# A change to a kernel

A Trainium2 kernel in raw Bass for eight cores. Each change is traced through the code before it is run; then its result is given, and at the end why.

## The inputs

The reference program's inputs, by name, type and shape, before any split over the cores:

~~~text
x: float32 [16, 128, 256]
ctx_2048: float32 [16, 128, 256]
mask_1x1x2048x2048_if1: int32 [1, 1, 256, 256]
mask_BxS2_bk0: bool [16, 128]
L0_attn_slope_rate: float32 [16, 1, 1]
L0_attn_w_qkv: float32 [6144, 256]
L0_attn_w_gate: float32 [2048, 256]
L0_attn_w_out: float32 [256, 2048]
L0_attn_norm_w: float32 [2048]
L0_xattn_wq: float32 [128, 128]
L0_xattn_bq: float32 [128]
L0_xattn_wk: float32 [128, 128]
L0_xattn_bk: float32 [128]
L0_xattn_wv: float32 [128, 128]
L0_xattn_bv: float32 [128]
L0_xattn_wo: float32 [128, 128]
L0_xattn_bo: float32 [128]
L0_ffn_gate_w: float32 [8, 256]
L0_ffn_shared_wg: float32 [352, 256]
L0_ffn_shared_wu: float32 [352, 256]
L0_ffn_shared_wd: float32 [256, 352]
L0_ffn_exp_wg: float32 [8, 176, 256]
L0_ffn_exp_wu: float32 [8, 176, 256]
L0_ffn_exp_wd: float32 [8, 256, 176]
L1_attn_Wq: float32 [256, 2048]
L1_attn_Wk: float32 [256, 1024]
L1_attn_Wv: float32 [256, 1024]
L1_attn_Wg: float32 [256, 8]
L1_attn_Wc: float32 [2048, 256]
L1_attn_bc: float32 [256]
L1_xattn_wq: float32 [256, 2048]
L1_xattn_wk: float32 [256, 512]
L1_xattn_wv: float32 [256, 512]
L1_xattn_wo: float32 [2048, 256]
L1_xattn_wk_ctx: float32 [256, 512]
L1_xattn_wv_ctx: float32 [256, 512]
L1_xattn_q_norm_w: float32 [128]
L1_xattn_k_norm_w: float32 [128]
L1_ffn_W_router: float32 [256, 8]
L1_ffn_W_gate: float32 [256, 688]
L1_ffn_W_up: float32 [256, 688]
L1_ffn_W_down: float32 [688, 256]
L1_ffn_sA_gate: float32 [256, 8]
L1_ffn_sB_gate: float32 [8, 688]
L1_ffn_sA_up: float32 [256, 8]
L1_ffn_sB_up: float32 [8, 688]
L1_ffn_sA_down: float32 [688, 8]
L1_ffn_sB_down: float32 [8, 256]
L1_ffn_A_gate: float32 [8, 256, 8]
L1_ffn_B_gate: float32 [8, 8, 688]
L1_ffn_A_up: float32 [8, 256, 8]
L1_ffn_B_up: float32 [8, 8, 688]
L1_ffn_A_down: float32 [8, 688, 8]
L1_ffn_B_down: float32 [8, 8, 256]
L1_ffn_expert_bias: float32 [8]
L2_attn_Wq: float32 [256, 32, 64]
L2_attn_bq: float32 [32, 64]
L2_attn_Wk: float32 [256, 8, 64]
L2_attn_bk: float32 [8, 64]
L2_attn_Wv: float32 [256, 8, 64]
L2_attn_bv: float32 [8, 64]
L2_attn_Wo: float32 [32, 64, 256]
L2_attn_bo: float32 [256]
L2_attn_sinks: float32 [32]
L2_ffn_A: float32 [8, 64, 256]
L2_ffn_Bw: float32 [8, 256, 64]
L2_ffn_Wg: float32 [8, 256]
L3_attn_Ws: float32 [256, 32]
L3_attn_Wa: float32 [256, 32]
L3_attn_Wo: float32 [256, 256]
L3_attn_bo: float32 [256]
L3_ffn_gate_w: float32 [16, 256]
L3_ffn_w1: float32 [16, 352, 256]
L3_ffn_w2: float32 [16, 256, 176]
L3_ffn_shared_w1: float32 [704, 256]
L3_ffn_shared_w2: float32 [256, 352]
~~~

## The kernel

This version passes the check below. Parts that the changes do not touch are left out, as marked.

~~~python
from contextlib import ExitStack
import concourse.bass as bass
import numpy as np
from concourse import mybir
F32 = mybir.dt.float32
F32R = mybir.dt.float32r
I32 = mybir.dt.int32
U8 = mybir.dt.uint8
ALU = mybir.AluOpType
ACT = mybir.ActivationFunctionType
AX = mybir.AxisListType.X
P = 128
B = 2
D = 256
KD = D // P
N = B * P
# ... lines 17 to 33 left out
class Core:
    def __init__(self, nc, ctx, dram):
# ... lines 36 to 41 left out
        self.bank = [ctx.enter_context(nc.psum_tensor(f"bank{i}", [P, 512], F32)) for i in range(8)]
        self.bank_n = [b[:, 0:N] for b in self.bank]
# ... lines 44 to 55 left out
        self.ident = self.constant("ident")
    def sb(self, name, shape, dt=F32, ctx=None):
        return (ctx or self.ctx).enter_context(self.nc.sbuf_tensor(name, shape, dt))
    def sem(self, name):
        self.sems_used += 1
        return self.shared_sems[self.sems_used - 1]
# ... lines 62 to 69 left out
    def weights(self, name):
        base = WEIGHT_BASE.get(name, 0)
        out = {}
        for part, lo, hi in WEIGHT_PARTS[name]:
            out[part] = self.arena[:, base + lo:base + hi]
        return out
    def load(self, eng, name):
# ... lines 77 to 79 left out
        if name == "L0a":
            first = width - HEAD_PAIRS * PAIR_SIZE + 6 * P
            pieces = [(self.first_loaded, first), (self.pair_loaded[0], PAIR_SIZE - 6 * P)]
            lo = 0
            for loaded, size in pieces + [(self.pair_loaded[r], PAIR_SIZE) for r in range(1, HEAD_PAIRS)]:
                eng.dma_start(self.arena[:, base + lo:base + lo + size], self.dram["w_L0a"][:, lo:lo + size]).then_inc(loaded, 16)
                lo += size
            return
        eng.dma_start(self.arena[:, base:base + width], self.dram[f"w_{name}"]).then_inc(self.weights_loaded[name], 16)
    def work(self, name):
        return self.carver(self.arena, *WORK[name])
    def exact_work(self):
        return self.carver(self.exact_parts, 0, EXACT_SIZE)
    def carver(self, area, lo, hi):
        taken = [lo]
        def carve(*shape):
            size = int(np.prod(shape))
            a = area[:, taken[0]:taken[0] + size]
            taken[0] += size
            assert taken[0] <= hi, (taken[0], hi)
            if len(shape) == 2:
                return a.rearrange("p (a b) -> p a b", a=shape[0])
            if len(shape) == 3:
# ... lines 103 to 114 stand in the diff
    return a.bitcast(F32R)
# ... lines 116 to 122 stand in the diff
        s["stats_done"], s["mv_done"], s["rstd_done"], s["xn_done"], s["turned"], s["features_done"])
    turned_bank = [core.bank[b][:, 0:D].rearrange("p (k t) -> p k t", k=KD) for b in range(B)]
    of_sequence = lambda a, b: a[:, :, b * P:(b + 1) * P]
    def vector(dve):
        nc.vector.memset(half, -0.5)
        dve.wait_ge(core.x_loaded, 16)
        nc.vector.bn_stats(stats[:, 0, :], core.x[:, 0, :]).then_inc(stats_done, 1)
        for b in range(B):
            dve.wait_ge(stats_done, b + 1)
            nc.vector.bn_aggr(mv[:, b, :], stats[:, b, :]).then_inc(mv_done, 1)
            if b + 1 < B:
                nc.vector.bn_stats(stats[:, b + 1, :], core.x[:, b + 1, :]).then_inc(stats_done, 1)
            dve.wait_ge(mv_done, b + 1)
            nc.vector.tensor_scalar(rstd[:, b:b + 1], mv[:, b, 1:2], LN_EPS, None, ALU.add).then_inc(s["eps_done"], 1)
        for b in range(B):
            dve.wait_ge(rstd_done, b + 1)
# ... lines 139 to 144 stand in the diff
                nc.vector.tensor_tensor(exact(of_sequence(s["xl"], b)), turned_bank[b], of_sequence(s["xh"], b),
                                        ALU.subtract).then_inc(features_done, 1)
    def gpsimd(pool):
        for b in range(B):
            pool.wait_ge(s["eps_done"], b + 1)
            nc.gpsimd.tensor_tensor(rstd[:, b:b + 1], rstd[:, b:b + 1], half[:, b:b + 1], ALU.pow).then_inc(rstd_done, 1)
    def tensor(pe):
        pe.wait_ge(core.const_loaded, 16)
        keep_clock(core)
        for b in range(B):
            pe.wait_ge(xn_done, b + 1)
            for k in range(KD):
                last = nc.tensor.transpose(turned_bank[b][:, k, :], xn[:, b, k * P:(k + 1) * P], core.ident)
            last.then_inc(turned, 1)
    def scalar(act):
        for b in range(B):
            act.wait_ge(turned, b + 1)
            if "xh" in s:
                nc.scalar.activation(exact(of_sequence(s["xh"], b)), turned_bank[b], ACT.Copy).then_inc(s["xh_done"], 1)
            else:
                nc.scalar.activation(core.xnT[:, :, b, :], turned_bank[b], ACT.Copy).then_inc(features_done, 1)
    return vector, gpsimd, tensor, scalar
def norm_state(core, name, carve, turn_to_features=True, exact_carve=None):
    names = ["stats_done", "mv_done", "eps_done", "rstd_done", "xn_done", "turned", "features_done"]
    s = {n: core.sem(f"{name}_{n}") for n in names + (["xh_done"] if exact_carve else [])}
# ... lines 170 to 177 left out
class SplitWeights:
    def __init__(self, core, name, weights, exact_carve):
        self.nc, self.weights, self.width = core.nc, weights, weights.shape[1] // KD
        self.high, self.low = exact_carve(KD * self.width), exact_carve(KD * self.width)
        self.high_done, self.done = core.sem(f"{name}_high_done"), core.sem(f"{name}_split_done")
    def split(self, dve):
        self.nc.vector.tensor_copy(exact(self.high), self.weights).then_inc(self.high_done, 1)
        dve.wait_ge(self.high_done, 1)
        self.nc.vector.tensor_tensor(exact(self.low), self.weights, self.high, ALU.subtract).then_inc(self.done, 1)
    def multiply(self, pe, out, s):
        pe.wait_ge(self.done, 1)
        columns = lambda part, k: exact(part[:, k * self.width:(k + 1) * self.width])
# ... lines 190 to 199 left out
                last = self.nc.tensor.matmul(out[:, b, :], exact(s["xl"])[:, k, b * P:(b + 1) * P], columns(self.high, k),
                                             start=False, stop=(k == KD - 1), skip_group_check=True)
        return last
def lightning_attention(core):
# ... lines 204 to 208 left out
    QKG, V = 3 * KD * P, KD * 2 * P
    AT = {"qkg0": (0, QKG), "v": (QKG, QKG + V), "qkg1": (QKG + V, 2 * QKG + V), "out": (2 * QKG + V, 2 * QKG + 2 * V)}
    SLOTS = 2
    block = core.sublayer()
    sem = lambda name: core.sem(f"L0a_{name}")
    carve, exact_carve = core.work("L0a"), core.exact_work()
    s = norm_state(core, "L0a", carve, exact_carve=exact_carve)
    xh, xl = exact(s["xh"]), exact(s["xl"])
    wh, wl = exact_carve(SLOTS, 2 * QKG + 2 * V), exact_carve(SLOTS, 2 * QKG + 2 * V)
# ... lines 218 to 223 left out
    q_bank, k_bank, _, g_bank, s_bank, o_bank = core.bank_n[0:6]
    v_bank, y_bank = core.bank[2][:, :], core.bank[6][:, :]
    def high(r, part):
        lo, hi = AT[part]
        return exact(wh[:, r % SLOTS, lo:hi])
    def low(r, part):
# ... lines 230 to 232 left out
    wh_done, wl_qkg_done, wl_vo_done = sem("wh_done"), sem("wl_qkg_done"), sem("wl_vo_done")
    q_made, k_made, v_made, g_made = sem("q_made"), sem("k_made"), sem("v_made"), sem("g_made")
# ... lines 235 to 238 left out
    ssq_made, msq_done, rms_done, y_made = sem("ssq_made"), sem("msq_done"), sem("rms_done"), sem("y_made")
    n_vector, n_gpsimd, n_tensor, n_scalar = normalise(core, s)
    over_tokens = lambda a: a.rearrange("p (b t) -> p b t", b=B)
    @block.gpsimd
    def _(pool):
        nc.gpsimd.memset(zeros, 0.0)
        n_gpsimd(pool)
        def rest(r, part):
            pool.wait_ge(wh_done, 4 * r + (2 if part == "v" else 4))
            lo, hi = AT[part]
            nc.gpsimd.tensor_tensor(low(r, part), pairs[:, r, lo:hi], wh[:, r % SLOTS, lo:hi],
                                    ALU.subtract).then_inc(wl_vo_done, 1)
# ... lines 251 to 284 left out
        for step in range(H + 2):
# ... lines 286 to 381 left out
        for step in range(H + 1):
# ... lines 383 to 415 left out
        def rest(h):
            lo, hi = AT[f"qkg{h % 2}"]
            dve.wait_ge(wh_done, 4 * (h // 2) + (1 if h % 2 == 0 else 3))
            nc.vector.tensor_tensor(low(h // 2, f"qkg{h % 2}"), pairs[:, h // 2, lo:hi], wh[:, h // 2 % SLOTS, lo:hi],
                                    ALU.subtract).then_inc(wl_qkg_done, 1)
# ... lines 421 to 449 left out
def channel_cross_attention(core):
# ... lines 451 to 453 left out
    SM, PT = 6, 12
# ... lines 455 to 458 left out
    SCALE = 1.0 / float(np.sqrt(np.float32(C)))
    w = core.weights("L0x")
    block = core.sublayer()
    sem = lambda name: core.sem(f"L0x_{name}")
    carve = core.work("L0x")
# ... lines 464 to 467 left out
    exact_carve = core.exact_work()
# ... lines 469 to 479 left out
    bank = core.bank
# ... lines 481 to 494 left out
    inverted, oT_done, y_made, y_added = sem("inverted"), sem("oT_done"), sem("y_made"), sem("y_added")
    n_vector, n_gpsimd, _, _ = normalise(core, s, tokens=q_all)
    both = lambda a: a.rearrange("p b d -> p (b d)")
# ... lines 498 to 522 left out
    def _(pe):
# ... lines 524 to 565 left out
        for step in range(made_at(SEQS - 1) + 6):
# ... lines 567 to 598 left out
            if step >= O_LAG and (step - O_LAG) % 2 == 0 and step <= made_at(SEQS - 1):
# ... lines 600 to 606 left out
                for kh in range(2):
                    for g in range(4):
                        left = v_one[:, m % 2, kh, 32 * g:32 * g + 32] if part == 0 else v_mask(n)
# ... lines 610 to 620 left out
    def _(act):
        act.wait_ge(core.weights_loaded["L0x"], 16)
        for i in range(B):
            act.wait_ge(proj_made, i + 1)
            bias = w["bk"] if i == 0 else w["bq"]
# ... lines 626 to 639 left out
        for step in range(UNITS + PT_LAG):
# ... lines 641 to 653 left out
            if step < UNITS:
# ... lines 655 to 658 left out
                for half in range(2):
                    last = nc.scalar.activation(probs[:, u % SM, half * D:(half + 1) * D],
                                                sm[:, u % SM, half * D:(half + 1) * D], ACT.Exp,
                                                bias=peak_neg[:, u % SM, half:half + 1], scale=-1.0)
                last.then_inc(exp_done, 1)
    @block.vector
    def _(dve):
# ... lines 666 to 687 left out
        for j in range(B // 2):
            dve.wait_ge(v_made, j + 1)
            nc.vector.tensor_tensor(v_all[:, 2 * j:2 * j + 2, :].rearrange("p b (h c) -> p (b h) c", h=2),
                                    t_bank[1][:, :].rearrange("p (a c) -> p a c", a=4), bv, ALU.add).then_inc(v_done, 1)
# ... lines 692 to 699 left out
        def add_to_x(i):
            dve.wait_ge(y_made, i + 1)
            xb = core.x[:, i, :]
            nc.vector.scalar_tensor_tensor(out=xb, in0=o_bank[i][:, 0:D], scalar=w["bo"], in1=xb,
                                           op0=ALU.add, op1=ALU.add).then_inc(y_added if i < SEQS - 1 else core.sublayer_done, 1)
        for step in range(made_at(SEQS - 1) + 8):
# ... lines 706 to 711 left out
            if 1 <= step <= UNITS:
                u = step - 1
                dve.wait_ge(masked, u + 1)
                for half in range(2):
                    part = sm[:, u % SM, half * D:(half + 1) * D]
                    last = nc.vector.tensor_tensor_reduce(out=part, in0=part, in1=fill[:, half * D:(half + 1) * D],
                                                          scale=1.0, scalar=3e38, op0=ALU.add, op1=ALU.min,
                                                          accum_out=peak_neg[:, u % SM, half:half + 1])
                last.then_inc(peak_done, 1)
            for i in range(SEQS):
                if step in (made_at(i) + 1, made_at(i) + 2):
                    invert_sums(i, step - made_at(i) - 1)
                if step == made_at(i) + 3:
                    normalise_heads(i)
                if step == made_at(i) + 7:
# ... lines 727 to 738 stand in the diff
        sem("logits_made"), sem("scored"), sem("route_step"), sem("share_done"), sem("share_turned"), sem("shareT_done"))
    logits = logits_bank[:, 0:B * E].rearrange("p (b e) -> p b e", b=B)
    gate_split = SplitWeights(core, name, gate, exact_carve)
    def logits_tensor(pe):
        gate_split.multiply(pe, logits, s).then_inc(logits_made, 1)
# ... lines 744 to 751 stand in the diff
            act.wait_ge(logits_made, 1)
            nc.scalar.activation(score, logits, ACT.Sigmoid).then_inc(scored, 1)
        else:
            act.wait_ge(step_done, 3)
# ... lines 756 to 762 stand in the diff
            done[0] += 1
# ... lines 764 to 810 stand in the diff
        step(nc.vector.tensor_copy(exact(share_parts[:, :, 0:R]), share))
        nc.vector.tensor_tensor(exact(share_parts[:, :, R:2 * R]), share, share_parts[:, :, 0:R],
                                ALU.subtract).then_inc(share_done, 1)
    return shareT, shareT_done, gate_split, (vector, logits_tensor, share_tensor, score_scalar, share_scalar)
# ... lines 815 to 845 stand in the diff
            core.load(sp, what)
# ... lines 847 to 890 stand in the diff
                out = y_bank[:, j * D:(j + 1) * D]
                nc.tensor.matmul(out, exact(hh[:, i % 2, tokens]), high, start=(i == 0 and j == 0), stop=False,
                                 skip_group_check=True)
                nc.tensor.matmul(out, exact(hh[:, i % 2, tokens]), low, start=False, stop=False, skip_group_check=True)
# ... lines 895 to 905 stand in the diff
            if i == 0:
                act.wait_ge(core.weights_loaded[name], 16)
# ... lines 908 to 978 stand in the diff
        last.then_inc(core.sublayer_done, 1)
def experts_0(core):
    experts(core, "L0f", 8, 2, "sigmoid", 14, 11, scale=2.5, floor=1e-20)
def experts_2(core):
    experts(core, "L2f", 8, 1, "softmax", 4, 4, gated=False, scale=4.0)
def experts_3(core):
    experts(core, "L3f", 16, 6, "softmax", 25, 22)
LOADS = {"L0f": ["L1a"], "L1x": ["L1f"], "L1f": ["L2a"], "L2a": ["L2f", "L3a"], "L2x": ["L3f"], "L2f": [], "L3a": [],
         "L3x": ["L3sel"], "L3f": []}
def power_attention(core):
    nc, HQ, HK, OFFSET, EPS = core.nc, 16, 8, 6.906768, 1e-6
    SCALE = 1.0 / 128 ** 0.5
    w = core.weights("L1a")
# ... lines 992 to 995 left out
    C_SLOTS = 3
    block = core.sublayer()
    sem = lambda n: core.sem(f"L1a_{n}")
    carve, exact_carve = core.work("L1a"), core.exact_work()
    s = norm_state(core, "L1a", carve, exact_carve=exact_carve)
    xh, xl = exact(s["xh"]), exact(s["xl"])
# ... lines 1002 to 1011 left out
    on_bank, y_bank, v_bank = core.bank[4:6], (core.bank[2][:, :], core.bank[6][:, :]), core.bank[7][:, :]
# ... lines 1013 to 1015 left out
    causalT, ones = core.constant("causalT"), core.constant("ones")
    over_t = lambda m: m.unsqueeze(1).to_broadcast([P, B, P])
    by_token = lambda m: m.rearrange("p (j t) -> p j t", j=B)
    g_made, gate_step, exp0_done, soft_done, log_done, cum_made, cum_done = (
        sem("g_made"), sem("gate_step"), sem("exp0_done"), sem("soft_done"), sem("log_done"), sem("cum_made"), sem("cum_done"))
# ... lines 1021 to 1028 left out
    zh_done, zl_done, y_made, x_step = sem("zh_done"), sem("zl_done"), sem("y_made"), sem("x_step")
    n_vector, n_gpsimd, n_tensor, n_scalar = normalise(core, s)
# ... lines 1031 to 1051 left out
        for step in range(HQ + 2):
# ... lines 1053 to 1060 left out
    def _(pe):
# ... lines 1062 to 1074 left out
        for step in range(HQ + 4):
# ... lines 1076 to 1105 left out
            if step < HQ and step % 4 == 1:
# ... lines 1107 to 1111 left out
                high, low = (exact(part[:, r % 2, :]).rearrange("p (k n) -> p k n", k=KD) for part in (v_high, v_low))
# ... lines 1113 to 1170 left out
        nc.scalar.activation(soft, soft, ACT.Ln, bias=1.0).then_inc(soft_done, 1)
        round_v(0)
        for step in range(HQ + 2):
# ... lines 1174 to 1247 left out
        for step in range(HQ + 4):
# ... lines 1249 to 1303 left out
    sem = lambda n: core.sem(f"L1x_{n}")
    carve = core.work("L1x")
# ... lines 1306 to 1310 left out
    sums = carve(2, 24)
    qT, kT, v = carve(2, 16, P), carve(2, 4, 2 * P), carve(2, 2, 512)
    sm, probs, pT, oT = s["xn"].rearrange("p (a b) d -> p a (b d)", a=2), carve(2, 512), carve(2, 512), carve(2, 256)
    peak, peak_neg, total = carve(2, 2), carve(2, 2), carve(2, 2)
# ... lines 1315 to 1317 left out
    p_bank, x_bank, s_bank, t_bank, o_bank, y_bank = (
        core.bank[0:2], core.bank[2], core.bank[3], core.bank[4], core.bank[5], core.bank[6:8])
# ... lines 1320 to 1328 left out
    p_turned, pT_done, o_made, oT_done, y_made = (
        sem("p_turned"), sem("pT_done"), sem("o_made"), sem("oT_done"), sem("y_made"))
    n_vector, n_gpsimd, n_tensor, n_scalar = normalise(core, s)
# ... lines 1332 to 1340 left out
        for step in range(LEAD + NU):
# ... lines 1342 to 1378 left out
        for step in range(STEPS):
# ... lines 1380 to 1447 left out
        for step in range(LEAD + NU + LAG_O):
# ... lines 1449 to 1502 left out
        for step in range(LEAD + NU):
# ... lines 1504 to 1557 left out
def sink_attention(core):
# ... lines 1559 to 1571 left out
    SM = 3
    block = core.sublayer()
    sem = lambda n: core.sem(f"L2a_{n}")
    carve = core.work("L2a")
# ... lines 1576 to 1580 left out
    peak, sinks, sink_part, total = carve(2, 8), carve(32), carve(2, 8), carve(2, 8)
    p_bank, x_bank, s_bank, t_bank, o_bank, y_bank = (
        core.bank[0], core.bank[1], core.bank[2:4], core.bank[4:6], core.bank[6], core.bank[7])
# ... lines 1584 to 1590 left out
    p_turned, pT_done, o_made, oT_done, y_made, y_read, bias_added = (
        sem("p_turned"), sem("pT_done"), sem("o_made"), sem("oT_done"), sem("y_made"), sem("y_read"), sem("bias_added"))
    n_vector, n_gpsimd, n_tensor, n_scalar = normalise(core, s)
# ... lines 1594 to 1601 left out
        for step in range(STEPS):
# ... lines 1603 to 1620 left out
        for step in range(STEPS):
# ... lines 1622 to 1688 left out
        for step in range(STEPS):
# ... lines 1690 to 1713 left out
    def _(dve):
# ... lines 1715 to 1733 left out
        for step in range(STEPS):
            if step < NP:
# ... lines 1736 to 1739 left out
                else:
                    r = ROPES.index(n)
                    bias = w["bk"] if kind == "k" else w["bq"][:, 512 * int(kind[1]):512 * int(kind[1]) + 512]
# ... lines 1743 to 1777 left out
            if step == SLOT[3]:
                dve.wait_ge(s["xn_done"], B)
                nc.vector.tensor_tensor(core.x[:, :, :], core.x[:, :, :], w["bo"].unsqueeze(1).to_broadcast([P, B, D]), ALU.add).then_inc(bias_added, 1)
# ... lines 1781 to 1783 left out
def lora_experts(core):
    nc, CH, R = core.nc, 6, 72
    w = core.weights("L1f")
    IN, DOWN = 2 * KD * P, D + R
    W, SLOTS, ROUTES = IN + DOWN, 4, 9
    chunk_w = w["chunks"].rearrange("p (c f) -> p c f", c=CH)
    block = core.sublayer()
    sem = lambda n: core.sem(f"L1f_{n}")
    carve, exact_carve = core.work("L1f"), core.exact_work()
    s = norm_state(core, "L1f", carve, exact_carve=exact_carve)
    xh, xl = exact(s["xh"]), exact(s["xl"])
# ... lines 1795 to 1801 stand in the diff
    factor, low_gate, low_up, low_down = (carve(N)[0:R, :] for _ in range(4))
    silu, h = carve(2, N), carve(2, N)
    g_bank, u_bank, y_bank = core.bank_n[0:2], core.bank_n[2:4], core.bank[6]
    a_bank, b_bank, factor_bank = (core.bank_n[n][0:R, :] for n in (4, 5, 6))
    select_done, wh_done, wl_done, ah_done, al_done = (
        sem("select_done"), sem("wh_done"), sem("wl_done"), sem("ah_done"), sem("al_done"))
    low_made, factor_made, chunk_down, low_down_made = sem("low_made"), sem("factor_made"), sem("chunk_down"), sem("low_down_made")
    factor_done, low_done, low_down_done = sem("factor_done"), sem("low_done"), sem("low_down_done")
    g_made, u_made, silu_done, h_done = sem("g_made"), sem("u_made"), sem("silu_done"), sem("h_done")
    hh_done, hl_done, y_made = sem("hh_done"), sem("hl_done"), sem("y_made")
    n_vector, n_gpsimd, n_tensor, n_scalar = normalise(core, s)
    @block.sync
    def _(sp):
        for what in LOADS["L1f"]:
            core.load(sp, what)
    @block.gpsimd
    def _(pool):
        n_gpsimd(pool)
        def rest(c):
            pool.wait_ge(wh_done, c + 1)
            nc.gpsimd.tensor_tensor(exact(wl[:, c % SLOTS, :]), chunk_w[:, c, :], wh[:, c % SLOTS, :], ALU.subtract).then_inc(wl_done, 1)
        rest(0)
        pool.wait_ge(ah_done, 1)
        nc.gpsimd.tensor_tensor(exact(al), w["a_in"], ah, ALU.subtract).then_inc(al_done, 1)
# ... lines 1826 to 1828 left out
    def _(pe):
        def three_passes(bank, high, low, stop, width=P):
# ... lines 1831 to 1837 left out
        def wide(c):
            if c >= 2:
                pe.wait_ge(h_done, c - 1)
            pe.wait_ge(wl_done, c + 1)
# ... lines 1842 to 1844 left out
        def low_rank(c):
            columns = slice(c * P, (c + 1) * P)
            nc.tensor.matmul(g_bank[c % 2], w["b_gate"][0:R, columns], low_gate, start=False, stop=True).then_inc(g_made, 1)
            nc.tensor.matmul(u_bank[c % 2], w["b_up"][0:R, columns], low_up, start=False, stop=True).then_inc(u_made, 1)
        def down(c):
            pe.wait_ge(hh_done, c + 1)
            pe.wait_ge(hl_done, c + 1)
            high, low = exact(wh[:, c % SLOTS, IN:W]), exact(wl[:, c % SLOTS, IN:W])
            h_high, h_low = exact(hh[:, c % 2, :]), exact(hl[:, c % 2, :])
            nc.tensor.matmul(a_bank, high[:, D:DOWN], h_high, start=(c == 0), stop=False)
            nc.tensor.matmul(a_bank, low[:, D:DOWN], h_high, start=False, stop=False)
            last = nc.tensor.matmul(a_bank, high[:, D:DOWN], h_low, start=False, stop=(c == CH - 1))
            if c == CH - 1:
                last.then_inc(low_down_made, 1)
            for j in range(B):
                tokens, out = slice(j * P, (j + 1) * P), y_bank[:, j * D:(j + 1) * D]
                nc.tensor.matmul(out, h_high[:, tokens], high[:, 0:D], start=(c == 0 and j == 0), stop=False, skip_group_check=True)
                nc.tensor.matmul(out, h_high[:, tokens], low[:, 0:D], start=False, stop=False, skip_group_check=True)
                last = nc.tensor.matmul(out, h_low[:, tokens], high[:, 0:D], start=False, stop=False, skip_group_check=True)
            last.then_inc(chunk_down, 1)
        n_tensor(pe)
        logits_tensor(pe)
        wide(0)
        pe.wait_ge(al_done, 1)
        for bank, at in ((a_bank, 0), (b_bank, KD * R)):
            last = three_passes(bank, exact(ah[:, at:at + KD * R]), exact(al[:, at:at + KD * R]), stop=True, width=R)
        last.then_inc(low_made, 1)
        wide(1)
# ... lines 1873 to 1879 stand in the diff
                low_rank(c)
            if 1 <= c < CH - 1:
                wide(c + 1)
            if c >= 1:
                down(c - 1)
        pe.wait_ge(low_down_done, 1)
        for j in range(B):
            last = nc.tensor.matmul(y_bank[:, j * D:(j + 1) * D], low_down[:, j * P:(j + 1) * P],
                                    w["b_down"][0:R, :], start=False, stop=True, skip_group_check=True)
        last.then_inc(y_made, 1)
    @block.scalar
    def _(act):
        def round_chunk(c):
            if c >= SLOTS:
                act.wait_ge(chunk_down, c - SLOTS + 1)
            nc.scalar.activation(exact(wh[:, c % SLOTS, :]), chunk_w[:, c, :], ACT.Copy).then_inc(wh_done, 1)
        act.wait_ge(core.weights_loaded["L1f"], 16)
        round_chunk(0)
# ... lines 1898 to 1904 stand in the diff
        act.wait_ge(factor_made, 1)
        nc.scalar.copy(factor, factor_bank).then_inc(factor_done, 1)
        for c in range(CH + 1):
            if c < CH:
                act.wait_ge(g_made, c + 1)
                if c >= 2:
                    act.wait_ge(h_done, c - 1)
                nc.scalar.activation(silu[:, c % 2, :], g_bank[c % 2], ACT.Silu).then_inc(silu_done, 1)
            if c >= 1:
                act.wait_ge(h_done, c)
                if c >= 3:
                    act.wait_ge(chunk_down, c - 2)
                nc.scalar.activation(exact(hh[:, (c - 1) % 2, :]), h[:, (c - 1) % 2, :], ACT.Copy).then_inc(hh_done, 1)
# ... lines 1918 to 1920 left out
    def _(dve):
        dve.wait_ge(core.weights_loaded["L1f"], 16)
        gate_split.split(dve)
        n_vector(dve)
        for _ in r_vector(dve):
# ... lines 1926 to 1930 left out
        for c in range(CH + 1):
            if c < CH:
                dve.wait_ge(silu_done, c + 1)
                dve.wait_ge(u_made, c + 1)
                if c >= 2:
                    dve.wait_ge(hl_done, c - 1)
                nc.vector.tensor_tensor(h[:, c % 2, :], u_bank[c % 2], silu[:, c % 2, :], ALU.mult).then_inc(h_done, 1)
            if c >= 1:
                dve.wait_ge(hh_done, c)
# ... lines 1940 to 1947 left out
def token_attention(core, name):
    nc = core.nc
    own = name == "L3a"
    SCALE = 1.0 / float(np.sqrt(32)) if own else 1.0 / 16
    w = core.weights(name)
    block = core.sublayer()
    sem = lambda n: core.sem(f"{name}_{n}")
    carve = core.work(name)
    s = norm_state(core, name, carve)
    sm, pT = carve(B, P), carve(B, P)
    peak, total = carve(B), carve(B)
    s_bank, v_bank, t_bank, y_bank = core.bank[0:2], core.bank[2:4], core.bank[4:6], core.bank[6:8]
# ... lines 1960 to 1968 left out
    inverted, p_done, p_turned, pT_done, y_made, b_added = (
        sem("inverted"), sem("p_done"), sem("p_turned"), sem("pT_done"), sem("y_made"), sem("b_added"))
    n_vector, n_gpsimd, n_tensor, n_scalar = normalise(core, s)
# ... lines 1972 to 2079 left out
def column_cross_attention(core):
    nc = core.nc
    SCALE = 1.0 / 16
    block = core.sublayer()
    sem = lambda n: core.sem(f"L3x_{n}")
    carve = core.work("L3x")
# ... lines 2086 to 2088 left out
    peak, total = carve(B, 2), carve(B, 2)
    s_bank, y_bank = core.bank[2:4], core.bank[4:6]
    scores_made, peak_done, peak_negated, exp_done = sem("scores_made"), sem("peak_done"), sem("peak_negated"), sem("exp_done")
    inverted, p_done, y_made = sem("inverted"), sem("p_done"), sem("y_made")
    n_vector, n_gpsimd, _, _ = normalise(core, s, tokens=xn)
# ... lines 2094 to 2216 left out
def arrays_of(i):
    T = np.transpose
# ... lines 2219 to 2236 left out
    hidden = lambda e, sh, f: rows(wide(np.concatenate([T(e.reshape(-1, D)), T(sh)], 1), f)).reshape(P, KD, -1, P)
    down = lambda e, sh: rows(np.concatenate([e.transpose(0, 2, 1).reshape(-1, D), T(sh)], 0)).reshape(P, -1, D)
# ... lines 2239 to 2281 left out
    rank = lambda a, sh: np.concatenate([a.transpose(1, 0, 2).reshape(a.shape[1], -1), sh], 1)
# ... lines 2283 to 2301 left out
        core = Core(nc, ctx, dram)
# ... lines 2303 to 2310 left out
        for first, end in zip(PARTS, (*PARTS[1:], len(core.sublayers))):
# ... lines 2312 to 2345 left out
    shared = arrays_of(inputs)
# ... lines 2347 to 2356 left out
~~~

## The check

Each version is built for the chip and then run in the instruction-level simulator with its race detector on. The run must end, and the outputs must be finite and agree with the reference within bounds. A version can fail by a data race, a semaphore race, a deadlock, NaN or inf, wrong values, a read of memory that it has not written, or a refusal by the build. The simulator fills memory that was never written with NaN and refuses most reads of bytes that still belong to an earlier tile.

## Change 1, to the kernel above

~~~diff
--- before.py
+++ after.py
@@ -103,12 +103,12 @@
                 return a.rearrange("p (a b c) -> p a b c", a=shape[0], b=shape[1])
             return a
         return carve
-ARENA = 37212
+ARENA = 37167
 WORK = {"L0a": (0, 9000), "L0x": (0, 22300), "L0f": (0, 9000), "L1a": (0, 9000), "L1x": (0, 17250), "L1f": (24500, ARENA),
         "L2a": (17200, 33690), "L2x": (0, 4600), "L2f": (0, 4600), "L3a": (0, 4600), "L3x": (0, 4600), "L3f": (0, 4600)}
-WEIGHT_BASE = {"L0a": 9000, "L0x": 34521, "L0f": 22300, "L1a": 9000, "L1x": 24500, "L1f": 17250, "L2a": 3600,
+WEIGHT_BASE = {"L0a": 9000, "L0x": 34476, "L0f": 22300, "L1a": 9000, "L1x": 24500, "L1f": 17250, "L2a": 3600,
                "L2f": 33690, "L3a": 36270, "L3f": 4600, "L3sel": 24000}
-EXACT_SIZE = 12288
+EXACT_SIZE = 12352
 HEAD_PAIRS = 8
 PAIR_SIZE = 10 * D
 def exact(a):
@@ -116,7 +116,7 @@
 def keep_clock(core):
     for _ in range(WARM):
         core.nc.tensor.matmul(core.bank[1][:, D:D + P], core.ident, core.ident, start=True, stop=True)
-def normalise(core, s, tokens=None):
+def normalise(core, s, tokens=None, before_low=None):
     nc = core.nc
     mv, rstd, half, xn, stats = s["mv"], s["rstd"], s["half"], s["xn"], s["stats"]
     stats_done, mv_done, rstd_done, xn_done, turned, features_done = (
@@ -139,6 +139,8 @@
             out = xn[:, b, :] if tokens is None else tokens[:, b, :]
             nc.vector.tensor_scalar(out, core.x[:, b, :], mv[:, b, 0:1], rstd[:, b:b + 1],
                                     ALU.subtract, ALU.mult).then_inc(xn_done, 1)
+        if before_low is not None:
+            before_low(dve)
         if "xl" in s:
             for b in range(B):
                 dve.wait_ge(s["xh_done"], b + 1)
@@ -727,12 +729,13 @@
                     add_to_x(i)
 def router(core, name, E, top, kind, s, gate, carve, exact_carve, bias=None, scale=1.0, floor=0.0, ones=0):
     nc = core.nc
+    R, KEPT = E + ones, E + 8 - top
+    BLANK, TAKEN = -2e38, -3e38
     logits_bank, turn_bank = core.bank[7][:, 0:N], core.bank[7][:, N:2 * N]
-    R = E + ones
-    score, chosen_by, rank, total = carve(B, E), carve(B, E), carve(B, E), carve(B)
-    share = carve(B, R)
-    share_parts, shareT = exact_carve(B, 2 * R), exact_carve(N)
-    ahead = carve(B * E * (E + 1))
+    of_psum = lambda at, n: core.bank[7][:, at:at + B * n].rearrange("p (b n) -> p b n", b=B)
+    score, left, kept, share, sums = of_psum(32, E), of_psum(64, KEPT), of_psum(112, E), of_psum(144, R), core.bank[7][:, 178:178 + B]
+    listed, best, total = carve(B, KEPT), carve(B, 8), carve(B)
+    share_parts, shareT = exact_carve(B, P), exact_carve(N)
     assert kind == "sigmoid" or scale == 2.0 ** round(np.log2(scale))
     sem = lambda n: core.sem(f"{name}_{n}")
     logits_made, scored, step_done, share_done, share_turned, shareT_done = (
@@ -744,8 +747,7 @@
     def share_tensor(pe):
         pe.wait_ge(share_done, 1)
         for b in range(B):
-            last = nc.tensor.matmul(turn_bank[0:2 * R, b * P:(b + 1) * P], share_parts[:, b, :], core.ident,
-                                    start=True, stop=True)
+            last = nc.tensor.transpose(turn_bank[:, b * P:(b + 1) * P], share_parts[:, b, :], core.ident)
         last.then_inc(share_turned, 1)
     def score_scalar(act):
         if kind == "sigmoid":
@@ -756,7 +758,7 @@
             nc.scalar.activation(score, score, ACT.Exp).then_inc(scored, 1)
     def share_scalar(act):
         act.wait_ge(share_turned, 1)
-        nc.scalar.copy(exact(shareT[0:2 * R, :]), turn_bank[0:2 * R, :]).then_inc(shareT_done, 1)
+        nc.scalar.copy(exact(shareT[:, :]), turn_bank).then_inc(shareT_done, 1)
     def vector(dve):
         done = [0]
         def step(instruction):
@@ -764,47 +766,47 @@
             instruction.then_inc(step_done, 1)
             dve.wait_ge(step_done, done[0])
         each = lambda a: a.unsqueeze(2).to_broadcast([P, B, E])
-        step(nc.vector.memset(ahead, 0.0))
+        nc.vector.memset(listed[:, :, E:KEPT], BLANK)
+        step(nc.vector.memset(share_parts, 0.0))
         if kind == "softmax":
             dve.wait_ge(logits_made, 1)
             step(nc.vector.tensor_reduce(total, logits, AX, ALU.max))
             step(nc.vector.tensor_tensor(score, logits, each(total), ALU.subtract))
             dve.wait_ge(scored, 1)
-            step(nc.vector.tensor_reduce(total, score, AX, ALU.add))
-            step(nc.vector.reciprocal(total, total))
-            step(nc.vector.scalar_tensor_tensor(out=score, in0=score, scalar=scale, in1=each(total), op0=ALU.mult, op1=ALU.mult))
-        dve.wait_ge(scored, 1)
-        by = score
-        if bias is not None:
-            step(nc.vector.tensor_tensor(chosen_by, score, bias.unsqueeze(1).to_broadcast([P, B, E]), ALU.add))
-            by = chosen_by
+            step(nc.vector.tensor_reduce(sums, score, AX, ALU.add))
+            step(nc.vector.reciprocal(total, sums))
+            step(nc.vector.scalar_tensor_tensor(out=listed[:, :, 0:E], in0=score, scalar=scale, in1=each(total),
+                                                op0=ALU.mult, op1=ALU.mult))
+        else:
+            dve.wait_ge(scored, 1)
+            if bias is not None:
+                step(nc.vector.tensor_tensor(listed[:, :, 0:E], score, bias.unsqueeze(1).to_broadcast([P, B, E]), ALU.add))
+            else:
+                step(nc.vector.tensor_copy(listed[:, :, 0:E], score))
         yield
-        h = E // 2
-        while h:
-            lower, upper = (by.rearrange("p b (k n) -> p (b k) n", n=2 * h)[:, :, at:at + h] for at in (0, h))
-            blocks = ahead.rearrange("p (m r) -> p m r", r=2 * h * (E + 1))
-            against = lambda rows, columns: blocks[:, :, rows * E:(rows + h) * E].rearrange(
-                "p m (i f) -> p m i f", f=E)[:, :, :, columns:columns + h]
-            shape = [P, B * E // (2 * h), h, h]
-            along_rows = lambda v: v.unsqueeze(3).to_broadcast(shape)
-            along_columns = lambda v: v.unsqueeze(2).to_broadcast(shape)
-            nc.vector.tensor_tensor(against(h, 0), along_columns(lower), along_rows(upper), ALU.is_ge)
-            last = nc.vector.tensor_tensor(against(0, h), along_columns(upper), along_rows(lower), ALU.is_gt)
-            h //= 2
+        for b in range(B):
+            last = nc.vector.max(best[:, b, :], listed[:, b, 0:E])
         step(last)
-        step(nc.vector.tensor_reduce(rank, ahead.rearrange("p (b r) -> p b r", b=B)[:, :, 0:E * E].rearrange(
-            "p b (e f) -> p b e f", f=E), AX, ALU.add))
+        step(nc.vector.memset(best[:, :, top:8], BLANK))
+        for b in range(B):
+            last = nc.vector.match_replace(left[:, b, :], best[:, b, :], listed[:, b, :], TAKEN)
+        step(last)
         yield
         if kind == "sigmoid":
-            step(nc.vector.scalar_tensor_tensor(out=score, in0=rank, scalar=float(top), in1=score, op0=ALU.is_lt, op1=ALU.mult))
-            step(nc.vector.tensor_reduce(total, score, AX, ALU.add))
-            step(nc.vector.tensor_scalar(total, total, floor, None, ALU.add))
-            step(nc.vector.reciprocal(total, total))
-            last = nc.vector.scalar_tensor_tensor(out=share[:, :, 0:E], in0=score, scalar=scale, in1=each(total),
+            value = listed[:, :, 0:E]
+            if bias is not None:
+                value = carve(B, E)
+                step(nc.vector.tensor_copy(value, score))
+            step(nc.vector.scalar_tensor_tensor(out=kept, in0=left[:, :, 0:E], scalar=TAKEN, in1=value,
+                                                op0=ALU.is_equal, op1=ALU.mult))
+            step(nc.vector.tensor_reduce(sums, kept, AX, ALU.add))
+            step(nc.vector.tensor_scalar(sums, sums, floor, None, ALU.add))
+            step(nc.vector.reciprocal(total, sums))
+            last = nc.vector.scalar_tensor_tensor(out=share[:, :, 0:E], in0=kept, scalar=scale, in1=each(total),
                                                   op0=ALU.mult, op1=ALU.mult)
         else:
-            last = nc.vector.scalar_tensor_tensor(out=share[:, :, 0:E], in0=rank, scalar=float(top), in1=score,
-                                                  op0=ALU.is_lt, op1=ALU.mult)
+            last = nc.vector.scalar_tensor_tensor(out=share[:, :, 0:E], in0=left[:, :, 0:E], scalar=TAKEN,
+                                                  in1=listed[:, :, 0:E], op0=ALU.is_equal, op1=ALU.mult)
         if ones:
             last = nc.vector.memset(share[:, :, E:R], scale)
         step(last)
@@ -815,31 +817,39 @@
 def experts(core, name, E, top, kind, chunks, routed, gated=True, **how):
     nc = core.nc
     w = core.weights(name)
-    PARTS_IN = 2 * KD if gated else KD
-    IN = PARTS_IN * P
+    GATES = 2 if gated else 1
+    IN = GATES * KD * P
     W = IN + D
     chunk_w = w["chunks"].rearrange("p (c f) -> p c f", c=chunks)
-    select_loaded = (w["select"] if "select" in w else core.weights("L3sel")["select"])[0:2 * E, :]
+    select_loaded = w["select"] if "select" in w else core.weights("L3sel")["select"]
     order = list(range(routed, chunks)) + list(range(routed))
     shared = chunks - routed
     SLOTS, LOW_SLOTS, LAG = 5, 4, 2
+    DEEP = 2 if gated else 4
+    assert shared or chunks <= DEEP
     block = core.sublayer()
     sem = lambda n: core.sem(f"{name}_{n}")
     carve, exact_carve = core.work(name), core.exact_work()
     s = norm_state(core, name, carve, exact_carve=exact_carve)
     xh, xl = exact(s["xh"]), exact(s["xl"])
     wh, wl = exact_carve(SLOTS, W), exact_carve(LOW_SLOTS, W)
-    select = exact(exact_carve(routed * P)[0:2 * E, :])
-    first, partly, h = (carve(2, N) for _ in range(3))
+    select = exact(exact_carve(routed * P))
+    first, partly = carve(DEEP, N), carve(2, N)
     hh, hl = exact_carve(2, N), exact_carve(2, N)
     shareT, shareT_done, gate_split, (r_vector, logits_tensor, share_tensor, score_scalar, share_scalar) = router(
         core, name, E, top, kind, s, w["router"], carve, exact_carve, **how)
-    g_bank, u_bank, c_bank, y_bank = core.bank_n[0:2], core.bank_n[2:4], core.bank_n[4:6], core.bank[6]
-    wh_done, wl_in_done, wl_down_done, select_done = sem("wh_done"), sem("wl_in_done"), sem("wl_down_done"), sem("select_done")
+    g_bank, u_bank, c_bank, y_bank = core.bank_n[0:DEEP], core.bank_n[2:4], core.bank_n[4:6], core.bank[6]
+    h = c_bank
+    wh_done, wl_done, select_done = sem("wh_done"), sem("wl_done"), sem("select_done")
     g_made, u_made, c_made, down_made = sem("g_made"), sem("u_made"), sem("c_made"), sem("down_made")
     first_done, partly_done, h_done = sem("first_done"), sem("partly_done"), sem("h_done")
     hh_done, hl_done, y_made = sem("hh_done"), sem("hl_done"), sem("y_made")
-    n_vector, n_gpsimd, n_tensor, n_scalar = normalise(core, s)
+    n_vector, n_gpsimd, n_tensor, n_scalar = normalise(core, s, before_low=gate_split.split)
+    def first_read(eng, i):
+        if not gated or i < shared:
+            eng.wait_ge(h_done, i + 1)
+        else:
+            eng.wait_ge(partly_done, i - shared + 1)
     @block.sync
     def _(sp):
         for what in LOADS[name]:
@@ -847,44 +857,56 @@
     @block.gpsimd
     def _(pool):
         n_gpsimd(pool)
+        pool.wait_ge(s["xn_done"], B)
         for i, c in enumerate(order):
             pool.wait_ge(wh_done, i + 1)
             if i >= LOW_SLOTS:
                 pool.wait_ge(down_made, i - LOW_SLOTS + 1)
-            nc.gpsimd.tensor_tensor(exact(wl[:, i % LOW_SLOTS, 0:IN]), chunk_w[:, c, 0:IN], wh[:, i % SLOTS, 0:IN],
-                                    ALU.subtract).then_inc(wl_in_done, 1)
+            nc.gpsimd.tensor_tensor(exact(wl[:, i % LOW_SLOTS, :]), chunk_w[:, c, :], wh[:, i % SLOTS, :],
+                                    ALU.subtract).then_inc(wl_done, 1)
     @block.tensor
     def _(pe):
         n_tensor(pe)
-        pe.wait_ge(s["features_done"], B)
         logits_tensor(pe)
-        def hidden(i, c):
-            if i >= 2:
-                pe.wait_ge(h_done, i - 1)
+        def hidden(i):
             high = exact(wh[:, i % SLOTS, 0:IN]).rearrange("p (j m) -> p j m", m=P)
             low = exact(wl[:, i % LOW_SLOTS, 0:IN]).rearrange("p (j m) -> p j m", m=P)
+            banks = (g_bank[i % DEEP], u_bank[i % 2])
+            def high_passes(n):
+                if n == 0 and i >= DEEP:
+                    pe.wait_ge(first_done, i - DEEP + 1)
+                if n == 1 and i >= 2:
+                    first_read(pe, i - 2)
+                for k in range(KD):
+                    nc.tensor.matmul(banks[n], high[:, n * KD + k, :], xh[:, k, :], start=(k == 0), stop=False)
+                    nc.tensor.matmul(banks[n], high[:, n * KD + k, :], xl[:, k, :], start=False, stop=False)
+            def low_passes(n):
+                pe.wait_ge(wl_done, i + 1)
+                for k in range(KD):
+                    last = nc.tensor.matmul(banks[n], low[:, n * KD + k, :], xh[:, k, :], start=False, stop=(k == KD - 1))
+                last.then_inc((g_made, u_made)[n], 1)
             pe.wait_ge(wh_done, i + 1)
-            for j in range(PARTS_IN):
-                bank = (g_bank, u_bank)[j // KD][i % 2]
-                nc.tensor.matmul(bank, high[:, j, :], xh[:, j % KD, :], start=(j % KD == 0), stop=False)
-                nc.tensor.matmul(bank, high[:, j, :], xl[:, j % KD, :], start=False, stop=False)
-            pe.wait_ge(wl_in_done, i + 1)
-            for j in range(PARTS_IN):
-                bank = (g_bank, u_bank)[j // KD][i % 2]
-                last = nc.tensor.matmul(bank, low[:, j, :], xh[:, j % KD, :], start=False, stop=(j % KD == KD - 1))
-                if j % KD == KD - 1:
-                    last.then_inc((g_made, u_made)[j // KD], 1)
-            if c < routed:
-                if c == 0:
-                    share_tensor(pe)
-                    pe.wait_ge(shareT_done, 1)
-                    pe.wait_ge(select_done, 1)
-                nc.tensor.matmul(c_bank[i % 2], select[:, c * P:(c + 1) * P], exact(shareT[0:2 * E, :]),
-                                 start=True, stop=True).then_inc(c_made, 1)
+            high_passes(0)
+            if i > 0:
+                low_passes(0)
+            if gated:
+                high_passes(1)
+            if i == 0:
+                low_passes(0)
+            if gated:
+                low_passes(1)
+        def choose(i):
+            c = order[i]
+            if c == 0:
+                pe.wait_ge(shareT_done, 1)
+                pe.wait_ge(select_done, 1)
+            if i >= 2:
+                pe.wait_ge(hl_done, i - 1)
+            nc.tensor.matmul(c_bank[i % 2], select[:, c * P:(c + 1) * P], exact(shareT[:, :]),
+                             start=True, stop=True).then_inc(c_made, 1)
         def down(i):
             pe.wait_ge(hh_done, i + 1)
             pe.wait_ge(hl_done, i + 1)
-            pe.wait_ge(wl_down_done, i + 1)
             high, low = exact(wh[:, i % SLOTS, IN:W]), exact(wl[:, i % LOW_SLOTS, IN:W])
             for j in range(B):
                 tokens = slice(j * P, (j + 1) * P)
@@ -895,11 +917,25 @@
                 last = nc.tensor.matmul(out, exact(hl[:, i % 2, tokens]), high, start=False, stop=(i == chunks - 1),
                                         skip_group_check=True)
             last.then_inc(down_made if i < chunks - 1 else y_made, 1)
-        for step in range(chunks + LAG):
-            if step < chunks:
-                hidden(step, order[step])
-            if step >= LAG:
-                down(step - LAG)
+        if shared:
+            for step in range(chunks + LAG):
+                if step == shared:
+                    share_tensor(pe)
+                if step < chunks:
+                    hidden(step)
+                    if step >= shared:
+                        choose(step)
+                if step >= LAG:
+                    down(step - LAG)
+        else:
+            for i in range(chunks):
+                hidden(i)
+            share_tensor(pe)
+            for step in range(chunks + 1):
+                if step < chunks:
+                    choose(step)
+                if step >= 1:
+                    down(step - 1)
     @block.scalar
     def _(act):
         def split(i):
@@ -908,71 +944,83 @@
             if i >= SLOTS:
                 act.wait_ge(down_made, i - SLOTS + 1)
             nc.scalar.activation(exact(wh[:, i % SLOTS, :]), chunk_w[:, order[i], :], ACT.Copy).then_inc(wh_done, 1)
+        def take_first(i):
+            act.wait_ge(g_made, i + 1)
+            if i >= DEEP:
+                first_read(act, i - DEEP)
+            nc.scalar.activation(first[:, i % DEEP, :], g_bank[i % DEEP], ACT.Silu if gated else ACT.Copy).then_inc(first_done, 1)
+        def round_h(i):
+            act.wait_ge(h_done, i + 1)
+            if i >= 2:
+                act.wait_ge(down_made, i - 1)
+            nc.scalar.activation(exact(hh[:, i % 2, :]), h[i % 2], ACT.Copy).then_inc(hh_done, 1)
         split(0)
         if "select" not in w:
             act.wait_ge(core.weights_loaded["L3sel"], 16)
         nc.scalar.activation(select, select_loaded, ACT.Copy).then_inc(select_done, 1)
         n_scalar(act)
+        split(1)
         score_scalar(act)
-        split(1)
-        for step in range(chunks + 1):
-            if step == shared:
-                share_scalar(act)
-            if step < chunks:
-                act.wait_ge(g_made, step + 1)
-                if step >= 2:
-                    act.wait_ge(h_done, step - 1)
-                nc.scalar.activation(first[:, step % 2, :], g_bank[step % 2],
-                                     ACT.Silu if gated else ACT.Copy).then_inc(first_done, 1)
-            if step + 2 < chunks:
-                split(step + 2)
-            if step >= 1:
-                i = step - 1
-                act.wait_ge(h_done, i + 1)
+        if shared:
+            for step in range(chunks + 1):
+                if step >= 1:
+                    round_h(step - 1)
+                if step == shared:
+                    share_scalar(act)
+                if step < chunks:
+                    take_first(step)
+                if step + 2 < chunks:
+                    split(step + 2)
+        else:
+            for i in range(chunks):
                 if i >= 2:
-                    act.wait_ge(down_made, i - 1)
-                nc.scalar.activation(exact(hh[:, i % 2, :]), h[:, i % 2, :], ACT.Copy).then_inc(hh_done, 1)
+                    split(i)
+                take_first(i)
+            share_scalar(act)
+            for i in range(chunks):
+                round_h(i)
     @block.vector
     def _(dve):
         dve.wait_ge(core.weights_loaded[name], 16)
-        gate_split.split(dve)
         n_vector(dve)
-        def hidden(i, c):
-            dve.wait_ge(first_done, i + 1)
+        def hidden(i):
+            c = order[i]
             if i >= 2:
                 dve.wait_ge(hl_done, i - 1)
-            source = first
+            dve.wait_ge(first_done, i + 1)
             if gated:
                 dve.wait_ge(u_made, i + 1)
-                out = partly if c < routed else h
-                last = nc.vector.tensor_tensor(out[:, i % 2, :], u_bank[i % 2], first[:, i % 2, :], ALU.mult)
-                source = partly
-            if c < routed:
-                dve.wait_ge(c_made, c + 1)
-                if gated:
-                    last.then_inc(partly_done, 1)
-                    dve.wait_ge(partly_done, c + 1)
-                last = nc.vector.tensor_tensor(h[:, i % 2, :], c_bank[i % 2], source[:, i % 2, :], ALU.mult)
-            last.then_inc(h_done, 1)
-        def rests(i):
-            dve.wait_ge(wh_done, i + 1)
-            if i >= LOW_SLOTS:
-                dve.wait_ge(down_made, i - LOW_SLOTS + 1)
-            nc.vector.tensor_tensor(exact(wl[:, i % LOW_SLOTS, IN:W]), chunk_w[:, order[i], IN:W], wh[:, i % SLOTS, IN:W],
-                                    ALU.subtract).then_inc(wl_down_done, 1)
+            if c >= routed:
+                nc.vector.tensor_tensor(h[i % 2], u_bank[i % 2], first[:, i % 2, :], ALU.mult).then_inc(h_done, 1)
+                return
+            source = first[:, i % DEEP, :]
+            if gated:
+                source = partly[:, i % 2, :]
+                nc.vector.tensor_tensor(source, u_bank[i % 2], first[:, i % 2, :], ALU.mult).then_inc(partly_done, 1)
+                dve.wait_ge(partly_done, c + 1)
+            dve.wait_ge(c_made, c + 1)
+            nc.vector.tensor_tensor(h[i % 2], c_bank[i % 2], source, ALU.mult).then_inc(h_done, 1)
+        def rest(i):
             dve.wait_ge(hh_done, i + 1)
-            nc.vector.tensor_tensor(exact(hl[:, i % 2, :]), h[:, i % 2, :], hh[:, i % 2, :], ALU.subtract).then_inc(hl_done, 1)
+            if i >= 2:
+                dve.wait_ge(down_made, i - 1)
+            nc.vector.tensor_tensor(exact(hl[:, i % 2, :]), h[i % 2], hh[:, i % 2, :], ALU.subtract).then_inc(hl_done, 1)
         routing = r_vector(dve)
-        for i, c in enumerate(order):
+        if not shared:
+            for _ in routing:
+                pass
+        for i in range(chunks):
             if i < shared:
                 next(routing, None)
-            elif i == shared:
+            if shared and i >= 1:
+                rest(i - 1)
+            if i == shared:
                 for _ in routing:
                     pass
-            hidden(i, c)
-            if i >= 1:
-                rests(i - 1)
-        rests(chunks - 1)
+            hidden(i)
+            if not shared and i >= 1:
+                rest(i - 1)
+        rest(chunks - 1)
         dve.wait_ge(y_made, 1)
         for j in range(B):
             last = nc.vector.tensor_tensor(core.x[:, j, :], y_bank[:, j * D:(j + 1) * D], core.x[:, j, :], ALU.add)
@@ -1795,7 +1843,7 @@
     wh, wl = exact_carve(SLOTS, W), exact_carve(SLOTS, W)
     ah, al = exact_carve(2 * KD * R), exact_carve(2 * KD * R)
     hh, hl = exact_carve(2, N), exact_carve(2, N)
-    select = exact(exact_carve(R)[0:2 * ROUTES, :])
+    select = exact(exact_carve(R))
     shareT, shareT_done, gate_split, (r_vector, logits_tensor, share_tensor, score_scalar, share_scalar) = router(
         core, "L1f", 8, 2, "sigmoid", s, w["router"], carve, exact_carve, bias=w["bias"], scale=0.125,
         floor=1e-8, ones=1)
@@ -1873,7 +1921,7 @@
         share_tensor(pe)
         pe.wait_ge(select_done, 1)
         pe.wait_ge(shareT_done, 1)
-        nc.tensor.matmul(factor_bank, select, exact(shareT[0:2 * ROUTES, :]), start=True, stop=True).then_inc(factor_made, 1)
+        nc.tensor.matmul(factor_bank, select, exact(shareT[:, :]), start=True, stop=True).then_inc(factor_made, 1)
         pe.wait_ge(low_done, 1)
         for c in range(CH + 1):
             if c < CH:
@@ -1898,7 +1946,7 @@
         nc.scalar.activation(exact(ah), w["a_in"], ACT.Copy).then_inc(ah_done, 1)
         n_scalar(act)
         score_scalar(act)
-        nc.scalar.activation(select, w["select"][0:2 * ROUTES, :], ACT.Copy).then_inc(select_done, 1)
+        nc.scalar.activation(select, w["select"], ACT.Copy).then_inc(select_done, 1)
         for c in range(1, SLOTS):
             round_chunk(c)
         share_scalar(act)
~~~

### Trace

1. Hunks in order.
- Sizes: `ARENA` 37212 to 37167, the L0x base 34521 to 34476, `EXACT_SIZE` 12288 to 12352.
- `normalise` gains `before_low`, called between the xn loop and the xl loop.
- `router`: `score`, `left`, `kept`, `share` and `sums` move into bank 7. `share_parts` becomes `(B, P)`, and ranking becomes `max` plus `match_replace`.
- `share_tensor` becomes a transpose; `share_scalar` copies all 128 rows.
- `experts`: `h` is `c_bank` (banks 4, 5). Ungated `DEEP` is 4. The Pool makes the whole of `wl`, and the PE, ACT and DVE loops are reordered.
- L1f: `select` and `shareT` use all rows.

2. Exact space. L3f: xh and xl 1024, `wh` 5*768 = 3840, `wl` 3072, `select` 22*128 = 2816, hh and hl 1024, `share_parts` 256, `shareT` 256, gate split 2*2*16 = 64. The sum is 12352, equal to `EXACT_SIZE`, taking xh and xl as KD*N each (their carve is left out). L0f gives 10912 and L1f 9960.

3. Arena. The L0f weights start at 22300: chunks 14*768 = 10752, select 1408, router 16, so the end is 34476, exactly the new L0x base. L0x ended at 37212, so its width is at most 2691, and 34476 + 2691 = 37167. L3a at 36270 now has 897 columns; its width is left out. The two areas together grow by 19 columns, 76 bytes; the rest of SBUF is left out.

4. Do the bank 7 regions overlap? For E = 16: logits 0..31, `score` 32..63, `left` has KEPT = 18, so 64..99, `kept` 112..143, `share` 144..175, `sums` 178..179, turn bank 256..511. For L1f, R = 9 ends `share` at 162. For E = 8, `left` is at most 30 wide. All are disjoint.

5. Does a DVE instruction take two PSUM inputs? The Trainium skill's PSUM page says the second would be read as zeros. Subtract: logits and SBUF `total`. Listed: `score` with SBUF bias or `total`. `kept`: `left` with `value`, which is `listed` or, with a bias, `carve(B, E)`, both SBUF. `share`: `kept` with `total`, or `left` with `listed`. The low share: `share` with SBUF `share_parts`. Product: `u_bank` with `first`; then `c_bank` with SBUF `source`; `rest`: `h` with `hh`. Every case has one PSUM tensor, and all writes are 4-byte.

6. Selection by hand, L0f: E = 8, top = 2, KEPT = 14. `max` over eight columns fills `best[0:8]`; slots 2..7 become -2e38. Columns 8..13 of `listed` hold six blanks from the unsignalled memset, which stands before `step(memset share_parts)` on the same queue. `match_replace` therefore marks two scores and six blanks with TAKEN. `is_equal` against the same immediate picks the two. L3f has two blanks and slots 6, 7. `listed` itself is not overwritten, so `value` survives. The `carve` inside the generator runs after the function's other carves and takes fresh columns.

7. Does the softmax step count still fit `act.wait_ge(step_done, 3)`? memset 1, reduce 2, subtract 3. Yes; DVE then waits on `scored`, so Exp in bank 7 is alone. PE uses bank 7 only for logits, before, and for the transpose after `share_done`; ACT reads the turn bank after `share_turned`.

8. Are the extra share rows written? `share_parts` is zeroed across 128 columns, then 2R columns are filled. The fp32 transpose fills 128 rows of `turn_bank`, and `exact(shareT[:, :])` is copied in full. Rows of `select` beyond 2R come from a full-partition DMA (`self.arena[:, ...]`) and meet zeros, so any finite filler contributes nothing.

9. The removed `pe.wait_ge(s["features_done"], B)`. Could hidden(0) overwrite bank 0 while xl is being made from `turned_bank[0]`? `multiply` reads `exact(s["xl"])` for both b, and its lines 190 to 199 are left out. L1f calls `n_tensor(pe)` then `logits_tensor(pe)` with no features wait between, so any wait guarding that xl read has to stand inside `multiply`. That is evidence from printed calls, with the wait itself unseen; it remains the main uncertainty.

10. `before_low=gate_split.split`: DVE makes xn, splits the gate, then waits on `xh_done`. PE transposes need only xn, and ACT needs only `turned`. There is no cycle, and weights were waited for before `n_vector`.

11. Gated run, shared = 3, order 11, 12, 13, 0...
- Trip 0: PE hidden(0) needs `wh_done` 1 and `wl_done` 1; DVE runs the first routing part, whose `scored` comes after PE logits, then h(0).
- Trip 1: ACT round_h(0), take_first(1), split(3); DVE rest(0), h(1).
- Trip 2: PE hidden(2) needs first_done 1 and h_done 1, then down(0). DVE finishes the routing (two yields, so the third `next` reaches the end) before rest(1).
- Trip 3: PE share_tensor needs share_done, already made. ACT round_h(2) needs down_made 1, then share_scalar. choose(3) needs hl_done 2, from rest(1). DVE rest(2), then h(3) with c_made 1.
- Middle i: split(i) at ACT step i-2 needs down_made i-4; Pool needs i-3, from PE step i-2; choose(i) needs rest(i-2), made in DVE trip i-1, which needs round_h(i-2), which needs down(i-4). All are earlier.
- Last: rest(chunks-1) needs down_made chunks-2, and down(chunks-1) gives `y_made`.
No cycle appears.

12. Slot reuse. `g_bank[i%2]`: first_done i-1. `u_bank`: `first_read(pe, i - 2)`, h_done while i-2 < 3, else partly_done i-4, the right count since c = i - 3. `first` has the same guard on ACT. `hh` and `hl`: down_made i-1 on both writers. `wl` down columns: hidden(i) already waited for wl_done i+1, which stands in for the removed `wl_down_done`. `wh`: down_made, whose matmuls followed Pool's read.

13. Banks 4 and 5. ACT round_h(i) reads after h_done; DVE rest reads after hh_done; PE choose(i+2) and DVE hidden(i+2) wait for hl_done i+1. Meanwhile DVE touches only the other bank or bank 7. Shared chunks write `h` from DVE, so no unwritten bytes are read.

14. L2f: four chunks, banks 0..3 used once each, `u_bank` idle. PE makes hidden 0..3; ACT take_first 0..3 with splits 2 and 3 needing no down. PE then transposes the shares. choose(2) needs hl_done 1: DVE order h0, h1, rest0 gives it. choose(1) needs none. rest(2) needs down(0), issued before choose(2). The run ends.

15. Weighing: no fault follows from the printed lines. The riskiest new access is the in-place `h` in `c_bank`, closed by `pe.wait_ge(hl_done, i - 1)` in `choose`. What remains is the unseen features wait in `multiply`, the unseen L3a width and the exactness of `is_equal` on TAKEN. The forecast is a pass.

Verdict before the run: it passes the check (chance of passing: 83 in 100).

### Result

The version passed the check. It also gave the right result on a Trainium2 chip.

## Why change 1 passed

A near version failed with a data race:

~~~text
PsumBankConflict: PSUM bank conflict (core 0): PE WRITE(bank4) and the earlier DVE READ(bank4) both use PSUM bank 4, partitions 0-31, and nothing orders them: the earlier instruction is DVE instruction #315 and engine PE is only synchronized with DVE instructions through #314.
Prior Instruction I-3121 : DVE TensorTensor wait:S[shared97]>=1 out=[dt.float32r@exact_parts_set+9856:[[12352, 128], [1, 256]]] in=[dt.float32@bank4_set+256:[[512, 128], [1, 256]], dt.float32@exact_parts_set+9344:[[12352, 128], [1, 256]]] op=AluOpType.subtract  update:S[shared102]++1
[cut]
~~~

From that version to this one:

~~~diff
--- before.py
+++ after.py
@@ -840,5 +840,5 @@
         core, name, E, top, kind, s, w["router"], carve, exact_carve, **how)
     g_bank, u_bank, c_bank, y_bank = core.bank_n[0:DEEP], core.bank_n[2:4], core.bank_n[4:6], core.bank[6]
-    h = [core.bank[4 + n][:, N:2 * N] for n in range(2)]
+    h = c_bank
     wh_done, wl_done, select_done = sem("wh_done"), sem("wl_done"), sem("select_done")
     g_made, u_made, c_made, down_made = sem("g_made"), sem("u_made"), sem("c_made"), sem("down_made")
@@ -902,5 +902,5 @@
                 pe.wait_ge(select_done, 1)
             if i >= 2:
-                pe.wait_ge(h_done, i - 1)
+                pe.wait_ge(hl_done, i - 1)
             nc.tensor.matmul(c_bank[i % 2], select[:, c * P:(c + 1) * P], exact(shareT[:, :]),
                              start=True, stop=True).then_inc(c_made, 1)
@@ -917,8 +917,5 @@
                 last = nc.tensor.matmul(out, exact(hl[:, i % 2, tokens]), high, start=False, stop=(i == chunks - 1),
                                         skip_group_check=True)
-                if i == chunks - 1:
-                    last.then_inc(y_made, 1)
-            if i < chunks - 1:
-                last.then_inc(down_made, 1)
+            last.then_inc(down_made if i < chunks - 1 else y_made, 1)
         if shared:
             for step in range(chunks + LAG):
@@ -1025,6 +1022,6 @@
                 rest(i - 1)
         rest(chunks - 1)
+        dve.wait_ge(y_made, 1)
         for j in range(B):
-            dve.wait_ge(y_made, j + 1)
             last = nc.vector.tensor_tensor(core.x[:, j, :], y_bank[:, j * D:(j + 1) * D], core.x[:, j, :], ALU.add)
         last.then_inc(core.sublayer_done, 1)
~~~

The easiest break is bank 4 or 5 in `experts`. With `h = c_bank`, one bank holds the `choose` matmul's output, then DVE's in-place product, which ACT's `round_h` and DVE's `rest` read. The next writers of that bank are `choose` and `hidden` two chunks later. In `choose`, `pe.wait_ge(hl_done, i - 1)` orders PE behind `rest(i - 2)`, which itself waited for `hh_done`, so the ACT read is covered too.

The near version gave `h` columns N to 2N of the same banks and waited only `pe.wait_ge(h_done, i - 1)`. That covers the product, not the later read. The message's I-3121 is that read: a subtract from `bank4_set+256`, from exact offsets 9344 to 9856. These are `hh` and `hl` slot 0 of L0f: 1024 + 3840 + 3072 + 1408 = 9344. DVE #315 is this `rest`; #314 is likely the product that raised `h_done`. The PE instruction is not named; likely it is `choose` two chunks later, first possible at `choose(4)` against `rest(2)`.

The rule is in the message and on the Trainium skill's PSUM page: two engines may not use one bank and quadrant at once, even at disjoint columns. The near version on a chip: not run.

The trace in hindsight. The forecast was right, and steps 13 and 15 decided it: they name `pe.wait_ge(hl_done, i - 1)`, the line the near version lacks. The recount holds, including 12352 for L3f, 10912 for L0f, 9960 for L1f and the waits of step 11. Step 9 rested on left-out lines of `multiply`, step 3 on the unprinted L3a width, and step 8 on finite filler in the unprinted `select` rows. The simulator pass, with its race detector, settles the first two there, and right values settle `is_equal` on TAKEN for this run. The chip's right result is separate evidence.

To carry over. When a change keeps a product in the PSUM bank that a later matmul rewrites, check that the matmul is ordered behind every reader, not only behind the product, since separate columns of one bank do not keep engines apart.
